# A change to a kernel

A Trainium2 kernel in Tile. Each change is traced through the code before it is run; then its result is given, and at the end why.

## The inputs

From the reference program:

~~~python
kernel_name = 'mk_prb_d2_jaxref_r8_9703f1'
~~~

The reference program's inputs, by name, type and shape:

~~~text
L0_attn_x: float32 [4, 256, 512]
L0_attn_Wq_d: float32 [512, 12]
L0_attn_bq_d: float32 [12]
L0_attn_W_qk: float32 [12, 128]
L0_attn_b_qk: float32 [128]
L0_attn_Wkv_d: float32 [512, 4]
L0_attn_bkv_d: float32 [4]
L0_attn_Wv_u: float32 [4, 512]
L0_attn_bv_u: float32 [512]
L0_attn_Wo: float32 [512, 512]
L0_attn_bo: float32 [512]
L0_ffn_W_gate: float16 [1792, 512]
L0_ffn_W_up: float16 [1792, 512]
L0_ffn_W_down: float16 [512, 1792]
L1_attn_in_proj_w: float32 [512, 2048]
L1_attn_conv_w: float32 [1024, 4]
L1_attn_conv_b: float32 [1024]
L1_attn_x_proj_w: float32 [64, 1024]
L1_attn_dt_proj_w: float32 [1024, 32]
L1_attn_dt_bias: float32 [1024]
L1_attn_A_log: float32 [1024, 16]
L1_attn_D_param: float32 [1024]
L1_attn_out_proj_w: float32 [512, 1024]
L1_attn_dt_ln_w: float32 [32]
L1_attn_B_ln_w: float32 [16]
L1_attn_C_ln_w: float32 [16]
L1_ffn_base_W: float32 [512, 512]
L1_ffn_router_W: float32 [8, 512]
L1_ffn_lora_A: float32 [8, 512, 16]
L1_ffn_lora_B: float32 [8, 16, 512]
~~~

## The kernel

This version passes the check below. Parts that the changes do not touch are left out, as marked.

~~~python
from contextlib import ExitStack
import concourse.bass as bass
import concourse.tile as tile
from concourse import mybir
from concourse._compat import with_exitstack
F16 = mybir.dt.float16
F32 = mybir.dt.float32
F32R = mybir.dt.float32r
AF = mybir.ActivationFunctionType
ALU = mybir.AluOpType
AX = mybir.AxisListType
PSUM = bass.MemoryType.PSUM
DRAM = bass.MemoryType.DRAM
P = 128
B, S, D = 4, 256, 512
T = B * S
NTB = T // P
HC = D // P
NH, KVL, QL = 32, 4, 12
M = 1792
MC = M // P
DIN, NST, KC, RK = 1024, 16, 4, 32
DC = DIN // P
NE, LR = 8, 16
NG = 4
NB = P // NG
LN_EPS = 1e-5
RMS_EPS = 1e-6
C_ID, C_REP, C_MK, C_MQ, C_REV, C_BLK, C_END = 0, 128, 256, 260, 264, 280, 344
V_CW, V_CB, V_DB, V_AL, V_D, V_END = 0, 4, 5, 6, 22, 23
# ... lines 31 to 55 left out
):
    nc = tc.nc
    mm = nc.tensor.matmul
    ctx.enter_context(tc.manual_schedule())
    keep = ctx.enter_context(tc.tile_pool(name="keep", bufs=1))
    x = keep.tile([P, NTB, D], F32, name="x")
    cst = keep.tile([P, C_END], F32, name="cst")
    def load_block(tb, eng):
        eng.dma_start(x[:, tb, :], x_d[tb * P : (tb + 1) * P, :])
    load_block(0, nc.scalar)
    nc.sync.dma_start(cst, cst_d)
    load_block(1, nc.scalar)
    load_block(2, nc.sync)
    load_block(3, nc.sync)
    ident = cst[:, C_ID : C_ID + P]
    rep = cst[:, C_REP : C_REP + P]
    eps = keep.tile([P, 3], F32, name="eps")
    nc.vector.memset(eps[:, 0:1], LN_EPS)
    nc.vector.memset(eps[:, 1:2], RMS_EPS)
    nc.vector.memset(eps[:, 2:3], -1.0)
    l0 = ctx.enter_context(ExitStack())
    psmm = ctx.enter_context(tc.tile_pool(name="psmm", bufs=3, space=PSUM))
    ps0 = ExitStack()
    pssc = ps0.enter_context(tc.tile_pool(name="pssc", bufs=2, space=PSUM))
    psav = ps0.enter_context(tc.tile_pool(name="psav", bufs=1, space=PSUM))
    att = ExitStack()
    ap1 = att.enter_context(tc.tile_pool(name="att", bufs=1, side="right"))
    wlat = ap1.tile([P, HC, 40], F32, name="wlat")
    nc.sync.dma_start(wlat[:, :, 0:32], wlat_d[:, :, 0:32])
    nc.sync.dma_start(wlat[:, :, 32:40], wlat_d[:, :, QL : QL + 8])
    wqk = ap1.tile([QL, 1 + 2 * P], F32, name="wqk")
    nc.sync.dma_start(wqk, wqk_d)
    blat = ap1.tile([P, 3], F32, name="blat")
    nc.sync.dma_start(blat, blat_d)
    mat = l0.enter_context(tc.tile_pool(name="mat", bufs=1))
    m_att = mat.tile([P, 2, D], F32, name="m_att")
    live = {}
    fold = ExitStack()
    make = fold.enter_context(tc.tile_pool(name="fold", bufs=1))
    bo = mat.tile([1, D + P], F32, name="bo")
    idh = ident.rearrange("p (g h r) -> p g h r", g=4, h=4)
    zq = make.tile([P, 4, 4 + P], F32, name="zq")
    nc.gpsimd.memset(zq, 0.0)
    zs = make.tile([40, 4, P], F32, name="zs")
    nc.gpsimd.memset(zs, 0.0)
    zz = make.tile([40, S], F32, name="zz")
    nc.gpsimd.memset(zz, 0.0)
    selq = ap1.tile([P, 4, 4 + P], F32R, name="selq")
    selk = ap1.tile([40, 4, P], F32R, name="selk")
    ks = ap1.tile([40, S], F32R, name="ks")
    mask = ap1.tile([P, 8], F32, name="mask")
    zk = ap1.tile([P, NTB, 56], F32, name="zk")
    nc.gpsimd.memset(zk, 0.0)
    mpl2 = []
    for i in range(2):
        t = ap1.tile([P, 2, 4, 32], F32, name=f"mpl{i}")
        nc.gpsimd.memset(t, 0.0)
        mpl2.append(t)
    def selections():
        zh = zq[:, :, 4:].rearrange("p g (h r) -> p g h r", h=4)
        for r in (0, 8):
            nc.gpsimd.tensor_copy(zh[:, :, :, r : r + 4], idh[:, :, :, 0:4])
        nc.gpsimd.tensor_copy(selq, zq)
        for h4 in range(4):
            for k in range(2):
                nc.gpsimd.tensor_copy(
                    zs[32 * k : 32 * k + 8, h4, 32 * h4 + 8 * k : 32 * h4 + 8 * k + 8].rearrange(
                        "p (a r) -> p a r", a=2
                    ),
                    ident[32 * k : 32 * k + 8, 32 * k : 32 * k + 4].unsqueeze(1)
                    .to_broadcast([8, 2, 4]),
                )
            nc.gpsimd.tensor_copy(
                zs[0:8, h4, 32 * h4 + 16 : 32 * h4 + 24], ident[0:8, 4:5].to_broadcast([8, 8])
            )
        nc.gpsimd.tensor_copy(selk, zs)
        nc.gpsimd.tensor_copy(ks, zz)
    def masks():
        nc.vector.tensor_reduce(
            mask, ident.rearrange("p (h r) -> p r h", h=4)[:, 16:24, :], AX.X, ALU.add
        )
        nc.vector.tensor_scalar_mul(mask, mask, -1.0)
    def fold_load():
        live["wvt"] = ffn.tile([P, 4, P], F32, tag="g", name="wvt", bufs=2)
        nc.sync.dma_start(live["wvt"], wvt_d)
        live["wo"] = ap1.tile([P, 4, D], F32, tag="pe", name="wo", bufs=2)
        nc.sync.dma_start(live["wo"], wo_d)
        nc.sync.dma_start(bo, bo_d)
    def fold_att(hf):
        wvt, wo = live["wvt"], live["wo"]
        pm = psmm.tile([P, D], F32, tag="mm", name="pm")
        for c in range(2):
            mm(pm, lhsT=wvt[:, 2 * hf + c, :], rhs=wo[:, 2 * hf + c, :],
               start=(c == 0), stop=(c == 1 and hf == 1))
        if hf == 0:
            mm(pm, lhsT=bo[:, D : D + P], rhs=bo[:, 0:D], start=False, stop=True)
        nc.scalar.copy(m_att[:, hf, :], pm)
    tok = {}
    def ln_begin(th):
        tok[th] = (
            ap1.tile([P, HC, 512], F32, tag="pe", name="xnT", bufs=2),
            tuple(ffn.tile([P, HC, 512], F32R, tag=f"x{n}", name=f"x{n}") for n in ("hi", "lo")),
            ap1.tile([P, 4, 2], F32, tag="ln_mv", name="mv"),
            ap1.tile([P, 4], F32, tag="ln_rs", name="rs"),
        )
    def ln_stats(th, i):
        mv = tok[th][2]
        st = ap1.tile([P, 6], F32, tag="ln_st", name="st", bufs=2)
        nc.vector.bn_stats(st, x[:, 4 * th + i, :])
        nc.vector.bn_aggr(mv[:, i, :], st)
    def ln_root(th, i, n):
        mv, rs = tok[th][2:]
        nc.scalar.activation(rs[:, i : i + n], mv[:, i : i + n, 1], AF.Sqrt, bias=eps[:, 0:1])
    def ln_scale(th, i, n):
        mv, rs = tok[th][2:]
        nc.vector.reciprocal(rs[:, i : i + n], rs[:, i : i + n])
        for k in range(i, i + n):
            xn = ap1.tile([P, D], F32, tag="ln_xn", name="xn", bufs=2)
            nc.vector.tensor_scalar(
                xn, x[:, 4 * th + k, :], mv[:, k, 0:1], rs[:, k : k + 1], ALU.subtract, ALU.mult
            )
            tok[th, k] = xn
    def ln_turn(th, i):
        xnT, (hi, lo) = tok[th][:2]
        pt = psmm.tile([P, HC, P], F32, tag="mm", name="pt")
        for hc in range(HC):
            nc.tensor.transpose(pt[:, hc, :], tok[th, i][:, hc * P : (hc + 1) * P], ident)
        w = slice(i * P, (i + 1) * P)
        nc.scalar.copy(hi[:, :, w], pt)
        nc.scalar.copy(xnT[:, :, w], pt)
        tok[th, i] = pt
    def ln_rest(th, i):
        hi, lo = tok[th][1]
        w = slice(i * P, (i + 1) * P)
        nc.vector.tensor_tensor(lo[:, :, w], tok[th, i], hi[:, :, w].bitcast(F32), ALU.subtract)
    qs, kms = {}, {}
    def latents(b):
        xnT = tok[b // 2][0][:, :, b % 2 * S : (b % 2 + 1) * S]
        pl = psmm.tile([P, 2, S], F32, tag="mm", name="pl")
        for hc in range(HC):
            mm(pl[:40, 0, :], lhsT=wlat[:, hc, :], rhs=xnT[:, hc, :],
               start=(hc == 0), stop=(hc == HC - 1))
        kT = ap1.tile([8, S], F32, tag="kT", name="kT")
        nc.scalar.activation(kT, pl[32:40, 0, :], AF.Identity, bias=blat[32:40, 2:3])
        nc.scalar.copy(ks[0:8, :], kT)
        nc.vector.tensor_tensor(ks[32:40, :], kT, ks[0:8, :].bitcast(F32), ALU.subtract)
        cq = ap1.tile([P, 512], F32, tag="rd", name="cq")[:QL, 0:S]
# ... lines 203 to 205 left out
        km = ap1.tile([P, 4, S], F32R, tag="km", name="km", bufs=2)
        for h in range(2):
            p = psmm.tile([P, 2, S], F32, tag="mm", name="pkm")
            for i in range(2):
                mm(p[:, i, :], lhsT=selk[:, 2 * h + i, :], rhs=ks, start=True, stop=True)
            (nc.scalar.copy if h else nc.vector.tensor_copy)(km[:, 2 * h : 2 * h + 2, :], p)
        kms[b] = km
        yield
        pq = psmm.tile([P, 2, S], F32, tag="mm", name="pq")
        q8 = ap1.tile([P, 2, S], F32, tag="q8", name="q8")
        for hf in range(2):
            mm(pq[:, hf, :], lhsT=wqk[:, 1 + hf * P : 1 + (hf + 1) * P], rhs=cq,
               start=True, stop=True)
        for hf in range(2):
            nc.vector.tensor_scalar(
                q8[:, hf, :], pq[:, hf, :], blat[:, hf : hf + 1], 1.0 / KVL**0.5,
                ALU.add, ALU.mult,
            )
        part = [ap1.tile([P, 2, S], F32R, tag=f"q{n}", name=f"q{n}") for n in ("hi", "lo")]
        nc.scalar.copy(part[0], q8)
        nc.vector.tensor_tensor(part[1], q8, part[0].bitcast(F32), ALU.subtract)
        yield
        pz = psmm.tile([P, 2, 8], F32, tag="mm", name="pz")
# ... lines 229 to 232 left out
        qg = ap1.tile([P, 4, 2, S], F32R, tag="qg", name="qg", bufs=2)
        qs[b] = qg
        for gq in range(4):
            p = psmm.tile([P, 2, S], F32, tag="mm", name="pqg")
            for hf in range(2):
                for k in range(2):
                    mm(p[:, hf, :], lhsT=selq[:, gq, 4 - 4 * k : 4 - 4 * k + P],
                       rhs=part[k][:, hf, :], start=(k == 0), stop=(k == 1))
            (nc.scalar.copy if gq % 2 else nc.vector.tensor_copy)(qg[:, gq], p)
            yield
    def scores_max(b, j):
        gq, hf, qb = j // 4, j // 2 % 2, j % 2
        sc = pssc.tile([P, 2, 512], F32, tag="sc", name="sc")
        for hp in range(2):
            mm(sc[:, hp, :], lhsT=qs[b][:, gq, hf, qb * P : (qb + 1) * P],
               rhs=kms[b][:, 2 * hp : 2 * hp + 2, :], start=True, stop=True)
        nc.vector.tensor_reduce(
            mpl2[b % 2][:, qb, :, 16 + 2 * gq + hf].rearrange("p (a i) -> p a i", a=2),
            sc.rearrange("p a (i k) -> p a i k", i=2), AX.X, ALU.max,
        )
    def put_max(b):
        pm = psmm.tile([P, S], F32, tag="mm", name="pmT")
# ... lines 255 to 267 left out
    def attend(b, k, t):
        c, h4 = k // 4, k % 4
        if t == 0:
            pes[b, k] = ap1.tile([P, 4, 512], F32, tag="pe", name="pe", bufs=2)
        sc = pssc.tile([P, 2, 512], F32, tag="sc", name="scT")
        for j in range(2):
            mm(sc[:, j, :], lhsT=kms[b][:, h4, c * P : (c + 1) * P], rhs=qs[b][:, 2 * t + j],
               start=True, stop=True)
        nc.scalar.activation(pes[b, k][:, 2 * t : 2 * t + 2, :], sc, AF.Exp)
    def weigh(b, k):
        c, h4 = k // 4, k % 4
        if k == 0:
            avs[b] = psav.tile([P, 2, S], F32, tag="av", name="av")
        for gq in range(4):
            mm(avs[b][32 * gq : 32 * gq + 32].rearrange("p a b -> p (a b)"),
               lhsT=zk[:, 2 * b + c, 24 - 8 * h4 : 56 - 8 * h4], rhs=pes[b, k][:, gq, :],
               start=(c == 0 and h4 == 0), stop=(c == 1 and h4 == 3))
    def normalize(b, ff):
        o8 = ap1.tile([P, 2, S], F32, tag="q8", name="o8")
        nc.scalar.copy(o8, avs[b])
        go(ff, 3)
        pd = psmm.tile([P, 2, S], F32, tag="mm", name="pden")
        mm(pd.rearrange("p a b -> p (a b)"), lhsT=rep, rhs=o8.rearrange("p a b -> p (a b)"),
           start=True, stop=True)
        rd = ap1.tile([P, 2, S], F32, tag="rd", name="rd")
# ... lines 293 to 302 left out
    NW = 2 * MC
    def load_w(i):
        if i < 2 * NW:
            t = ffn.tile([P, HC, P], F32R, tag="wgu", name="wgu", bufs=5)
            nc.gpsimd.dma_start(t, wgu_d[i % NW // 2, :, i % 2])
            wgus[i] = t
    def gate_up(th):
        hi, lo = hids[th]
        xs = tok[th][1]
        for m in range(MC):
            for k in range(2):
# ... lines 314 to 317 left out
                ps = psmm.tile([P, 512], F32, tag="mm", name="pg" if k == 0 else "pu")
# ... lines 319 to 324 left out
                if k == 0:
                    g = ffn.tile([P, 512], F32, tag="g", name="g", bufs=2)
# ... lines 327 to 333 left out
    def down(th, i):
        tb = 4 * th + i
        po = psmm.tile([P, D], F32, tag="mm", name="po")
# ... lines 337 to 340 left out
        for m in range(MC):
            for j in range(2):
                mm(po, lhsT=hids[th][j][:, m, i * P : (i + 1) * P], rhs=wd[:, m, :],
                   start=False, stop=(m == MC - 1 and j == 1))
            if m < MC - 1 or th:
                yield
        nc.vector.tensor_tensor(x[:, tb, :], x[:, tb, :], po, ALU.add)
        yield
    def go(gen, n=1000):
        for _ in range(n):
            if next(gen, 1) == 1:
                break
    def hidden(th):
        o8ns[th] = hid.tile([P, 2, 512], F32, tag="o8n", name="o8n")
        hids[th] = tuple(
            hid.tile([P, MC, 512], F32R, tag=f"h{n}", name=f"h{n}") for n in ("hi", "lo")
        )
    def attention(b, ff, after, first, step, side=()):
# ... lines 359 to 380 left out
    ffn = att.enter_context(tc.tile_pool(name="ffn", bufs=1, side="right"))
# ... lines 382 to 403 left out
    hid = l0.enter_context(tc.tile_pool(name="hid", bufs=1))
    wd = hid.tile([P, MC, D], F32R, name="wd")
# ... lines 406 to 412 left out
    for j in range(16):
        scores_max(0, j)
        if j in (4, 8):
            fold_att(j // 8)
            go(ff, 1)
        else:
            go(ff, 2 if j % 3 else 1)
        if j % 2 == 1:
            go(second, 1)
    go(second)
    attention(0, ff, True, 8, 4)
    attention(1, ff, False, 8, 2, [(ln_begin, 1)] + [(ln_stats, 1, i) for i in range(4)]
              + [(ln_root, 1, 0, 4), (ln_scale, 1, 0, 2)])
# ... lines 426 to 447 left out
    ff = gate_up(1)
    attention(2, ff, True, 10, 4)
    attention(3, ff, False, 10, 4)
    go(ff)
    att.close()
    ps0.close()
    w1 = ctx.enter_context(tc.tile_pool(name="w1", bufs=1, side="right"))
    psx = ctx.enter_context(tc.tile_pool(name="psx", bufs=1, space=PSUM))
    psy = ctx.enter_context(tc.tile_pool(name="psy", bufs=1, space=PSUM))
    psb = ctx.enter_context(tc.tile_pool(name="psb", bufs=1, space=PSUM))
    scr = ctx.enter_context(tc.tile_pool(name="scr", bufs=4, space=DRAM))
    HALF = DC // 2
    NP = DC // 2
    NU = NST // NG
    PER = DC * NU
    xns, xcs, nrms, dts, szs, crows = {}, {}, {}, {}, {}, {}
    def weights(d, c0):
        t = w1.tile([P, 2, HC, P], F32, tag="w_in", name="w_in", bufs=3)
        nc.sync.dma_start(t, d[:, c0 : c0 + 2])
        return t
    w_of = {}
    w_of["x", 0, 0] = weights(inx_d, 0)
    vec = w1.tile([P, DC, V_END], F32, name="vec")
    nc.sync.dma_start(vec, vec_d)
    w_of["x", 0, 1] = weights(inx_d, 2)
    xpw = w1.tile([P, DC, 64], F32, name="xpw")
    nc.sync.dma_start(xpw, xp_d)
    lnw = w1.tile([64, 1], F32, name="lnw")
    nc.sync.dma_start(lnw, lnw_d)
    dtw = w1.tile([RK, DIN], F32, name="dtw")
    nc.sync.dma_start(dtw, dtw_d)
    w_of["x", 0, 2] = weights(inx_d, 4)
    al = w1.tile([P, DC, NG, NST], F32, tag="u", name="al")
    for n in range(NG):
        for k in range(NG):
            nc.sync.dma_start(
                al[n * NB : (n + 1) * NB, :, k, :],
                vec_d[k * NB : (k + 1) * NB, :, V_AL : V_AL + NST],
            )
    aneg = w1.tile([P, DC, NG, NU], F32, name="aneg")
    stack = w1.tile([P, NB], F32, name="stack")
    bcsel = w1.tile([64, 2, NU, P], F32, name="bcsel")
    nc.vector.tensor_copy(
        bcsel.rearrange("p k g (n j) -> p (k g n) j", n=NG),
        ident[0:64, RK : RK + 2 * NST].unsqueeze(2).to_broadcast([64, 2 * NST, NB]),
    )
    nc.vector.tensor_reduce(stack, ident.rearrange("p (n j) -> p j n", n=NG), AX.X, ALU.add)
    dgs = w1.tile([P, DC, P], F32, name="dgs")
    pads = []
    for i in range(2):
        t = w1.tile([P, 2, KC - 1 + S], F32, name=f"pad{i}")
        nc.gpsimd.memset(t[:, :, 0 : KC - 1], 0.0)
        pads.append(t)
    decay = []
    def decay_tile(pool):
        t = pool.tile([P, NG, S], F32, name=f"decay{len(decay)}")
        nc.gpsimd.memset(t[:, :, 0:1], 0.0)
        decay.append(t)
    decay_tile(w1)
    ysum = psy.tile([P, S], F32, name="ysum")
    brow = [psb.tile([P, 2, S], F32, name=f"brow{i}") for i in range(2)]
    def odd(b):
        return act if b % 2 else w1
    def exp_set():
        nc.scalar.preload_act_table_set("natural_log_exp_and_others")
    def inv_root(out, v, e):
        nc.scalar.activation(out, v, AF.Ln, bias=e)
        nc.scalar.activation(out, out, AF.Exp, scale=-0.5)
    def norm_stats(b):
        mv = w1.tile([P, 2, 2], F32, tag="mv1", name="mv1", bufs=2)
        for i in range(2):
            st = w1.tile([P, 6], F32, tag="st1", name="st1", bufs=2)
            nc.vector.bn_stats(st, x[:, 2 * b + i, :])
            nc.vector.bn_aggr(mv[:, i, :], st)
        rs = w1.tile([P, 2], F32, tag="rsn", name="rsn", bufs=2)
        inv_root(rs, mv[:, :, 1], eps[:, 0:1])
        live["ln", b] = mv, rs
    def norm_scale(b):
        mv, rs = live["ln", b]
        sh = w1.tile([P, 2], F32, tag="sh1", name="sh1", bufs=2)
        nc.vector.scalar_tensor_tensor(sh, mv[:, :, 0], -1.0, rs, ALU.mult, ALU.mult)
        out = []
        for i in range(2):
            t = w1.tile([P, D], F32, tag="xnt", name="xnt", bufs=2)
            nc.scalar.activation(t, x[:, 2 * b + i, :], AF.Identity, bias=sh[:, i : i + 1],
                                 scale=rs[:, i : i + 1])
            out.append(t)
        live["xnt", b] = out
    def norm_turn(b, i):
        pt = psmm.tile([P, HC, P], F32, tag="mm", name="pt")
        for hc in range(HC):
            nc.tensor.transpose(pt[:, hc, :], live["xnt", b][i][:, hc * P : (hc + 1) * P], ident)
        live["pt", b, i] = pt
    def norm_copy(b, i):
        if i == 0:
            xns[b] = odd(b).tile([P, HC, S], F32, tag="xn1T", name="xn1T")
        nc.scalar.copy(xns[b][:, :, i * P : (i + 1) * P], live["pt", b, i])
    def px_mm(b, p, i):
        if i == 0:
            live["px", b, p] = psmm.tile([P, 2, S], F32, tag="mm", name="px")
        w, px = w_of["x", b, p], live["px", b, p]
        for hc in range(HC):
            mm(px[:, i, :], lhsT=w[:, i, hc, :], rhs=xns[b][:, hc, :],
               start=(hc == 0), stop=(hc == HC - 1))
    def conv_in(b, p):
        px = live["px", b, p]
        if p == 0:
            xcs[b] = (act if b % 3 else w1).tile([P, DC, S], F32, tag=f"xc{b % 3}", name="xc")
        nc.scalar.copy(pads[p % 2][:, :, KC - 1 :], px)
        for i in range(2):
            v = vec[:, 2 * p + i, :]
            nc.scalar.activation(xcs[b][:, 2 * p + 1, :] if i else px[:, 0, :], px[:, i, :],
                                 AF.Identity, bias=v[:, V_CB : V_CB + 1],
                                 scale=v[:, V_CW + KC - 1 : V_CW + KC])
        tp = w1.tile([P, KC - 1, S], F32, tag="tap", name="tap")
        for k in range(KC - 1):
            nc.scalar.activation(tp[:, k, :], pads[p % 2][:, 1, k : k + S], AF.Identity,
                                 scale=vec[:, 2 * p + 1, V_CW + k : V_CW + k + 1])
        live["tap"] = tp
    def conv_taps(b, p):
        px, c = live["px", b, p], 2 * p
        for k in range(KC - 1):
            nc.vector.scalar_tensor_tensor(
                px[:, 0, :] if k < KC - 2 else xcs[b][:, c, :], pads[p % 2][:, 0, k : k + S],
                vec[:, c, V_CW + k : V_CW + k + 1], px[:, 0, :], ALU.mult, ALU.add,
            )
        xc = xcs[b][:, c + 1, :]
        for k in range(KC - 1):
            nc.gpsimd.tensor_tensor(xc, xc, live["tap"][:, k, :], ALU.add)
    def conv_silu(b, z=None):
        nc.scalar.activation(xcs[b], xcs[b], AF.Silu)
        if z is not None:
            gate_silu(*z)
        else:
            exp_set()
    def pp_mm(b, h):
        if h == 0:
            live["pp"] = psmm.tile([P, 2, S], F32, tag="mm", name="pp")
        for c in range(h * HALF, (h + 1) * HALF):
            mm(live["pp"][:64, 0, :], lhsT=xpw[:, c, :], rhs=xcs[b][:, c, :],
               start=(c == 0), stop=(c == DC - 1))
    def pp_square(b):
        pp = live["pp"]
        sq = w1.tile([64, S], F32, tag="sq", name="sq")
        nc.scalar.activation(sq, pp[:64, 0, :], AF.Square)
        mm(pp[:64, 1, :], lhsT=cst[:64, C_BLK : C_BLK + 64], rhs=sq, start=True, stop=True)
        live["rs"] = w1.tile([64, S], F32, tag="sq", name="rs1")
        inv_root(live["rs"], pp[:64, 1, :], eps[:64, 1:2])
    def pp_norm(b):
        rs = live["rs"]
        nrms[b] = w1.tile([64, S], F32, tag="nrm", name="nrm")
        nc.vector.scalar_tensor_tensor(
            nrms[b], live["pp"][:64, 0, :], lnw[:, 0:1], rs, ALU.mult, ALU.mult
        )
    def b_rows(b, i):
        for g in (2 * i, 2 * i + 1):
            mm(brow[i][:, g % 2, :], lhsT=bcsel[:, 0, g, :], rhs=nrms[b], start=True, stop=True)
    def c_rows(b, i):
        pc = psmm.tile([P, 2, S], F32, tag="mm", name="pcr")
        for j in range(2):
            mm(pc[:, j, :], lhsT=bcsel[:, 1, 2 * i + j, :], rhs=nrms[b], start=True, stop=True)
        if i == 0:
            crows[b] = odd(b).tile([P, NU, S], F32, tag="cr", name="cr")
        nc.scalar.copy(crows[b][:, 2 * i : 2 * i + 2, :], pc)
    def step_in(b, h, q):
        if q == 0:
            dts[b, h] = odd(h).tile([P, HALF, S], F32, tag="dt", name="dt")
            live["u"] = w1.tile([P, HALF, S], F32, tag="u", name="u")
        pd = psmm.tile([P, 2, S], F32, tag="mm", name="pdt")
        for i in range(2):
            c = h * HALF + 2 * q + i
            mm(pd[:, i, :], lhsT=dtw[:, c * P : (c + 1) * P], rhs=nrms[b][0:RK, :],
               start=True, stop=True)
        for i in range(2):
            j = 2 * q + i
            db = vec[:, h * HALF + j, V_DB : V_DB + 1]
            nc.scalar.activation(live["u"][:, j, :], pd[:, i, :], AF.Abs, bias=db)
            nc.scalar.activation(dts[b, h][:, j, :], pd[:, i, :], AF.Relu, bias=db)
    def step_exp(b, h, q=slice(0, 4)):
        if q.start == 0:
            live["lw"] = w1.tile([P, HALF, S], F32, tag="lw", name="lw")
            live["e"] = w1.tile([P, HALF, S], F32, tag="e", name="e")
        u, w, e = (live[n][:, q, :] for n in ("u", "lw", "e"))
        nc.scalar.activation(u, u, AF.Exp, scale=-1.0)
        nc.scalar.activation(w, u, AF.Identity, bias=1.0)
        nc.scalar.activation(e, w, AF.Identity, bias=eps[:, 2:3])
        nc.scalar.activation(w, w, AF.Ln)
    def step_out(b, h, q, k):
        s = slice(2 * q, 2 * q + 2)
        e, dt = live["e"][:, s, :], dts[b, h][:, s, :]
        if k == 0:
            nc.gpsimd.tensor_tensor(e, live["u"][:, s, :], e, ALU.subtract)
        elif k == 1:
            nc.gpsimd.tensor_tensor(e, e, live["lw"][:, s, :], ALU.add)
        else:
            nc.gpsimd.tensor_tensor(dt, dt, e, ALU.add)
            send("dt", b, 2 * h + q, dt)
    def step_x(b, p):
        du = w1.tile([P, 2, S], F32, tag="xnt", name="du", bufs=2)
        q = 2 * (p % (NP // 2))
        nc.gpsimd.tensor_tensor(
            du, dts[b, p // (NP // 2)][:, q : q + 2, :], xcs[b][:, 2 * p : 2 * p + 2, :], ALU.mult
        )
        send("du", b, p, du)
    def send(n, b, p, t):
        live[n, b, p] = scr.tile([2, P, S], F32, tag=n, name=f"{n}d")
        nc.sync.dma_start(live[n, b, p].rearrange("c p t -> p c t"), t)
    def spread(n, b, c):
        t = w1.tile([P, NG, S], F32, tag=f"{n}s", name=f"{n}s", bufs=2)
        src = live[n, b, c // 2][c % 2].rearrange("(k j) t -> j k t", k=NG)
        for i in range(NG):
            nc.sync.dma_start(t[i * NB : (i + 1) * NB], src)
        live[n + "s", b, c] = t
    def pz_mm(b, p, i):
        if i == 0:
            live["pz", b, p] = psmm.tile([P, 2, S], F32, tag="mm", name="pz1")
        w, pz = w_of["z", b, p], live["pz", b, p]
        for hc in range(HC):
            mm(pz[:, i, :], lhsT=w[:, i, hc, :], rhs=xns[b][:, hc, :],
               start=(hc == 0), stop=(hc == HC - 1))
    def gate_silu(b, *ps):
        for p in ps:
            szs[b, p] = act.tile([P, 2, S], F32, tag="sz", name="sz", bufs=4)
            nc.scalar.activation(szs[b, p], live["pz", b, p], AF.Silu)
        exp_set()
    def decays(u):
        b, c, g = u // PER, u % PER // NU, u % NU
        da = decay[u % len(decay)]
        for k in range(NG):
            nc.scalar.activation(da[:, k, 1:], live["dts", b, c][:, k, 1:], AF.Exp,
                                 scale=aneg[:, c, k, g : g + 1])
    def scan_in(u):
        b, c, g = u // PER, u % PER // NU, u % NU
        bx = psx.tile([P, NG, S], F32, tag="bx", name="bx")
        nc.vector.tensor_tensor(
            bx, brow[g // 2][:, g % 2, :].unsqueeze(1).to_broadcast([P, NG, S]), live["dus", b, c], ALU.mult
        )
        live["bx"] = bx
    def scan(u, parts=1):
        b, c, g = u // PER, u % PER // NU, u % NU
        da, bx = decay[u % len(decay)], live["bx"]
        h = act.tile([P, NG, S], F32, tag="h", name="h", bufs=2)
        hc = act.tile([P, NG, S], F32, tag="hc", name="hc", bufs=3)
        for k in range(parts):
            n = slice(k * NG // parts, (k + 1) * NG // parts)
            nc.vector.tensor_tensor_scan(
                h[:, n].rearrange("p n t -> p (n t)"), da[:, n].rearrange("p n t -> p (n t)"),
                bx[:, n].rearrange("p n t -> p (n t)"), 0.0, ALU.mult, ALU.add,
            )
            nc.gpsimd.tensor_tensor(
                hc[:, n], h[:, n],
                crows[b][:, g, :].unsqueeze(1).to_broadcast([P, NG // parts, S]), ALU.mult,
            )
        live["hc", u] = hc
    def states_sum(u):
        b, c, g = u // PER, u % PER // NU, u % NU
        hc = live.pop(("hc", u))
        if g == 0:
            mm(ysum, lhsT=dgs[:, c, :], rhs=xcs[b][:, c, :], start=True, stop=False)
        for k in range(NG):
            mm(ysum[k * NB : (k + 1) * NB, :], lhsT=stack, rhs=hc[:, k, :],
               start=False, stop=(g == NU - 1))
    def close_chunk(b, c):
        nc.vector.tensor_tensor(
            xcs[b][:, c, :], ysum, szs[b, c // 2][:, c % 2, :], ALU.mult
        )
    def router(b, i):
        if i == 0:
            live["ml"] = act.tile([P, 2, NE + P], F32, tag="ml", name="ml")
        pr = psmm.tile([P, NE + P], F32, tag="mm", name="pr")
        for hc in range(HC):
            mm(pr, lhsT=xns[b][:, hc, i * P : (i + 1) * P], rhs=rl[:, hc, :],
               start=(hc == 0), stop=(hc == HC - 1))
        nc.scalar.copy(live["ml"][:, i, :], pr)
    m1 = w1.tile([P, 2], F32, name="m1")
    b2 = w1.tile([P, 2], F32, name="b2")
    ex = w1.tile([P, 2, NE], F32, name="ex")
    sel2 = w1.tile([P, 2, NE], F32, name="sel2")
    rev = cst[:, C_REV : C_REV + 2 * NE].rearrange("p (i e) -> p i e", e=NE)
    def over(v):
        return v.unsqueeze(2).to_broadcast([P, 2, NE])
    def first_of(out, tmp, val, top):
        nc.vector.tensor_reduce(top, val, AX.X, ALU.max)
        nc.vector.tensor_tensor(tmp, val, over(top), ALU.is_equal)
        nc.vector.tensor_tensor(tmp, tmp, rev, ALU.mult)
        nc.vector.tensor_reduce(m1, tmp, AX.X, ALU.max)
        nc.vector.tensor_tensor(out, tmp, over(m1), ALU.is_equal)
    def route_exp(b):
        lg = live["ml"][:, :, 0:NE]
        nc.vector.tensor_reduce(m1, lg, AX.X, ALU.max)
        nc.vector.tensor_tensor(ex, lg, over(m1), ALU.subtract)
        nc.scalar.activation(ex, ex, AF.Exp)
    def route(b):
        w = psx.tile([P, NG, S], F32, tag="bx", name="w")
        m2 = w[:, 0, 0:2]
        sel, best, tmp = (
            w[:, k, 0 : 2 * NE].rearrange("p (i e) -> p i e", e=NE) for k in (1, 2, 3)
        )
        first_of(sel, sel, ex, m2)
        nc.vector.scalar_tensor_tensor(best, sel, -4.0, ex, ALU.mult, ALU.add)
        first_of(sel2, tmp, best, b2)
        nc.vector.tensor_tensor(sel, sel, sel2, ALU.add)
        nc.vector.tensor_tensor(sel, sel, ex, ALU.mult)
        nc.vector.tensor_tensor(m2, m2, b2, ALU.add)
        nc.vector.reciprocal(b2, m2)
        nc.vector.scalar_tensor_tensor(sel, sel, 2.0, over(b2), ALU.mult, ALU.mult)
        mid = act.tile([P, 2, NE, LR], F32, tag="mid", name="mid")
        for i in range(2):
            nc.vector.tensor_tensor(
                mid[:, i], live["ml"][:, i, NE:].rearrange("p (e r) -> p e r", r=LR),
                sel[:, i, :].unsqueeze(2).to_broadcast([P, NE, LR]), ALU.mult,
            )
        live["mid"] = mid
    def expert_turn(b):
        pt = psmm.tile([P, S], F32, tag="mm", name="pt1")
        for i in range(2):
            nc.tensor.transpose(
                pt[:, i * P : (i + 1) * P], live["mid"][:, i].rearrange("p e r -> p (e r)"), ident
            )
        live["mt"] = act.tile([P, S], F32, tag="mt", name="mt")
        nc.scalar.copy(live["mt"], pt)
    def dense(b, i, k):
        if k == 0:
            live["po", b, i] = psmm.tile([P, D], F32, tag="mm", name="po1")
        for hc in (2 * k, 2 * k + 1):
            mm(live["po", b, i], lhsT=xns[b][:, hc, i * P : (i + 1) * P], rhs=bw[:, hc, :],
               start=(hc == 0), stop=False)
    def expert_out(b, i):
        mm(live["po", b, i], lhsT=live["mt"][:, i * P : (i + 1) * P], rhs=lb,
           start=False, stop=False)
    def out_mm(b, i, c):
        mm(live["po", b, i], lhsT=xcs[b][:, c, i * P : (i + 1) * P], rhs=ow[:, c, :],
           start=False, stop=(c == DC - 1))
    def out_x(b, i):
        tb = 2 * b + i
        nc.vector.tensor_tensor(x[:, tb, :], x[:, tb, :], live.pop(("po", b, i)), ALU.add)
        nc.sync.dma_start(out_d[tb * P : (tb + 1) * P, :], x[:, tb, :])
    def load_x(b, p):
        w_of["x", b, p] = weights(inx_d, 2 * p)
    def load_z(b, p):
        w_of["z", b, p] = weights(inz_d, 2 * p)
# ... lines 789 to 797 left out
    for p in range(NP):
# ... lines 799 to 802 left out
        if p == 0:
            load_x(0, 3)
            for c in range(DC):
                nc.gpsimd.tensor_scalar(
                    dgs[:, c, :], ident, vec[:, c, V_D : V_D + 1], 1.0, ALU.mult, ALU.mult
                )
        elif p < 3:
# ... lines 810 to 812 left out
    go(ff, 14)
    for n in range(NG):
        w = slice(n * NB, (n + 1) * NB)
        nc.scalar.activation(
            aneg[w], al[w].rearrange("p c k (g n) -> p c k g n", n=NG)[:, :, :, :, n], AF.Exp
        )
    nc.gpsimd.tensor_scalar(aneg, aneg, -1.0, 1.0, ALU.mult, ALU.mult)
    pp_mm(0, 0)
    pp_mm(0, 1)
# ... lines 822 to 824 left out
    for q in range(2):
        step_in(0, 0, q)
        step_exp(0, 0, slice(2 * q, 2 * q + 2))
        for k in range(3):
            step_out(0, 0, q, k)
        step_x(0, q)
        spread("dt", 0, q)
        spread("du", 0, q)
    b_rows(0, 0)
    c_rows(0, 0)
    go(ff, 4 * (MC + 2) - 35)
    scan_in(0)
    l0.close()
    act = ctx.enter_context(tc.tile_pool(name="act", bufs=1))
    decay_tile(act)
    decay_tile(act)
    bw = act.tile([P, HC, D], F32, name="bw")
    rl = act.tile([P, HC, NE + P], F32, name="rl")
    lb = act.tile([P, D], F32, name="lb")
    ow = act.tile([P, DC, D], F32, name="ow")
# ... lines 845 to 849 left out
    def put(b, s, f, *a):
        at.setdefault(b * PER + s, []).append((f, a))
    def put_late(b, s, f, *a):
        late_at.setdefault(b * PER + s, []).append((f, a))
    for b in range(B):
        nxt = b + 1
        if b:
            put(b, 0, b_rows, b, 1)
            put(b, 0, spread, "du", b, 1)
            for c in range(DC):
                put(b, c // 2, out_mm, b - 1, 1, c)
            put(b, 5, out_x, b - 1, 1)
            put(b, 4, dense, b - 1, 0, 0)
            put(b, 5, dense, b - 1, 0, 1)
# ... lines 864 to 866 left out
            put(b, 15, out_x, b - 1, 0)
        else:
            for p in range(2):
                for i in range(2):
                    put(b, 2 * p + i, pz_mm, b, p, i)
        put(b, 0 if b else 4, gate_silu, b, 0, 1)
        put(b, 1, step_in, b, 1, 0)
        put(b, 2, step_in, b, 1, 1)
        put(b, 3, step_exp, b, 1)
        for q in range(2):
            for k in range(3):
                put(b, 5 + 3 * q + k, step_out, b, 1, q, k)
        for p in (2, 3):
# ... lines 880 to 890 left out
        if nxt < B:
# ... lines 892 to 909 left out
            put(b, 22, step_in, nxt, 0, 1)
            put(b, 22, c_rows, nxt, 0)
            put(b, 23, step_exp, nxt, 0)
            put(b, 23, c_rows, nxt, 1)
            for q in range(2):
                for k in range(3):
# ... lines 916 to 919 left out
            put(b, 30, step_x, nxt, 1)
            put(b, 30, b_rows, nxt, 0)
            put(b, 31, spread, "dt", nxt, 1)
            put(b, 23, load_z, nxt, 0)
            put(b, 25, load_z, nxt, 1)
            for k, u in enumerate((27, 28, 29, 31)):
                put(b, u, pz_mm, nxt, k // 2, k % 2)
            put(b, 16, router, b, 0)
            put(b, 20, router, b, 1)
            put(b, 22, route_exp, b)
            put(b, 23, route, b)
            put(b, 24, expert_turn, b)
            put(b, 25, dense, b, 1, 0)
            put(b, 26, dense, b, 1, 1)
            put(b, 27, expert_out, b, 1)
        else:
            put(b, 6, router, b, 0)
            put(b, 7, router, b, 1)
            put(b, 9, route_exp, b)
            put(b, 10, route, b)
            put(b, 12, expert_turn, b)
            put(b, 17, dense, b, 0, 0)
            put(b, 18, dense, b, 0, 1)
            put(b, 18, expert_out, b, 0)
            put(b, 20, dense, b, 1, 0)
            put(b, 21, dense, b, 1, 1)
            put(b, 21, expert_out, b, 1)
    total = B * PER
    late = []
    decays(0)
    decays(1)
    b_rows(0, 1)
    c_rows(0, 1)
    for u in range(total + 2):
        if u + 2 < total:
            decays(u + 2)
        for f, a in at.get(u, ()):
            f(*a)
        if u < total:
            if u:
                scan_in(u)
        last = u - 2
        if last >= 0 and last % NU == NU - 1:
            c = last % PER // NU
            close_chunk(last // PER, c)
            if last // PER == B - 1:
                late.append(c)
        if u < total:
            scan(u, 1 if u < total - 1 else 4)
            if u == 0:
                go(ff)
        for f, a in late_at.get(u, ()):
            f(*a)
        if late and u >= total - PER + 22:
            c = late.pop(0)
            for i in range(2):
                out_mm(B - 1, i, c)
        if 1 <= u <= total:
            states_sum(u - 1)
    for i in range(2):
        for c in late:
            out_mm(B - 1, i, c)
        out_x(B - 1, i)
def _layout(i):
    import numpy as np
    def f32(shape):
        return np.zeros(shape, np.float32)
    def chunked(w, n=P):
        return w.reshape(-1, n, w.shape[1]).transpose(1, 0, 2)
    row = np.arange(P)
    hh, r, h4 = row // 8, row % 8, (row // 8) % 4
# ... lines 991 to 996 left out
    cst[:, C_REV : C_REV + 2 * NE] = np.tile(np.arange(NE, 0, -1), 2)[None, :]
# ... lines 998 to 1027 left out
    )
    lora_a = i["L1_ffn_lora_A"].transpose(1, 0, 2).reshape(D, NE * LR)
    return {
        "x": i["L0_attn_x"].reshape(T, D),
        "cst": cst,
# ... lines 1033 to 1050 left out
        "rl": chunked(np.concatenate([i["L1_ffn_router_W"].T, lora_a], axis=1)),
        "lb": i["L1_ffn_lora_B"].reshape(NE * LR, D),
    }
def kernel(**inputs):
# ... lines 1055 to 1060 left out
    for name, a in laid.items():
        a = np.ascontiguousarray(a)
        arrays[f"in_{name}"] = a
        args.append(
            nc.dram_tensor(f"in_{name}", a.shape, mybir.dt.from_np(a.dtype), kind="ExternalInput").ap()
        )
    args.append(nc.dram_tensor("out_0", (T, D), F32, kind="ExternalOutput").ap())
    with tile.TileContext(nc) as tc:
        block_kernel(tc, *args)
    r = run_bass_kernel_spmd(nc, [arrays], core_ids=[0])
    return r.results[0]["out_0"].reshape(B, S, D)
~~~

## The check

Each version is built for the chip and then run in the instruction-level simulator with its race detector on. The run must end, and the outputs must be finite and agree with the reference within bounds. A version can fail by a data race, a semaphore race, a deadlock, NaN or inf, wrong values, a read of memory that it has not written, or a refusal by the build. The simulator fills memory that was never written with NaN and refuses most reads of bytes that still belong to an earlier tile. Tile gives a tile its slot at its first write; tiles of one tag take their slots in the order in which the code first writes them, while other ready work may be reordered; a deadlock over slots is found when the kernel is built.

## Change 1, to the kernel above

~~~diff
--- before.py
+++ after.py
@@ -69,10 +69,12 @@
     load_block(3, nc.sync)
     ident = cst[:, C_ID : C_ID + P]
     rep = cst[:, C_REP : C_REP + P]
-    eps = keep.tile([P, 3], F32, name="eps")
+    eps = keep.tile([P, 4], F32, name="eps")
     nc.vector.memset(eps[:, 0:1], LN_EPS)
     nc.vector.memset(eps[:, 1:2], RMS_EPS)
     nc.vector.memset(eps[:, 2:3], -1.0)
+    nc.vector.memset(eps[:, 3:4], 0.0)
+    zero = eps[:, 3:4]
     l0 = ctx.enter_context(ExitStack())
     psmm = ctx.enter_context(tc.tile_pool(name="psmm", bufs=3, space=PSUM))
     ps0 = ExitStack()
@@ -504,8 +506,10 @@
         nc.gpsimd.memset(t[:, :, 0:1], 0.0)
         decay.append(t)
     decay_tile(w1)
-    ysum = psy.tile([P, S], F32, name="ysum")
     brow = [psb.tile([P, 2, S], F32, name=f"brow{i}") for i in range(2)]
+    ysum = brow[1][:, 1, :]
+    dhalf = psy.tile([P, 2, S], F32, name="dhalf")
+    nc.vector.memset(dhalf[:, :, 0:1], 0.0)
     def odd(b):
         return act if b % 2 else w1
     def exp_set():
@@ -600,15 +604,21 @@
             nrms[b], live["pp"][:64, 0, :], lnw[:, 0:1], rs, ALU.mult, ALU.mult
         )
     def b_rows(b, i):
-        for g in (2 * i, 2 * i + 1):
+        for g in ((0, 1), (2,))[i]:
             mm(brow[i][:, g % 2, :], lhsT=bcsel[:, 0, g, :], rhs=nrms[b], start=True, stop=True)
     def c_rows(b, i):
         pc = psmm.tile([P, 2, S], F32, tag="mm", name="pcr")
-        for j in range(2):
-            mm(pc[:, j, :], lhsT=bcsel[:, 1, 2 * i + j, :], rhs=nrms[b], start=True, stop=True)
+        n = 1 if i == 2 else 2
+        for j in range(n):
+            mm(pc[:, j, :], lhsT=bcsel[:, 0, NU - 1, :] if i == 2 else bcsel[:, 1, 2 * i + j, :],
+               rhs=nrms[b], start=True, stop=True)
         if i == 0:
             crows[b] = odd(b).tile([P, NU, S], F32, tag="cr", name="cr")
-        nc.scalar.copy(crows[b][:, 2 * i : 2 * i + 2, :], pc)
+        if i == 2:
+            live["b3"] = w1.tile([P, S], F32, tag="b3", name="b3")
+            nc.scalar.copy(live["b3"], pc[:, 0, :])
+        else:
+            nc.scalar.copy(crows[b][:, 2 * i : 2 * i + 2, :], pc)
     def step_in(b, h, q):
         if q == 0:
             dts[b, h] = odd(h).tile([P, HALF, S], F32, tag="dt", name="dt")
@@ -667,38 +677,66 @@
                start=(hc == 0), stop=(hc == HC - 1))
     def gate_silu(b, *ps):
         for p in ps:
-            szs[b, p] = act.tile([P, 2, S], F32, tag="sz", name="sz", bufs=4)
+            szs[b, p] = act.tile([P, 2, S], F32, tag="sz", name="sz", bufs=3)
             nc.scalar.activation(szs[b, p], live["pz", b, p], AF.Silu)
         exp_set()
-    def decays(u):
-        b, c, g = u // PER, u % PER // NU, u % NU
-        da = decay[u % len(decay)]
-        for k in range(NG):
-            nc.scalar.activation(da[:, k, 1:], live["dts", b, c][:, k, 1:], AF.Exp,
-                                 scale=aneg[:, c, k, g : g + 1])
+    def place(u):
+        return u // PER, u % PER // NU, u % NU
+    def apart(u):
+        return u % NU == NU - 1
+    def decays(u, half=0):
+        b, c, g = place(u)
+        da = decay[g] if g < NU - 1 else dhalf
+        if half:
+            da = live["bx"] = psx.tile([P, NG, S], F32, tag="bx", name="dlast")[:, 0:2]
+            nc.scalar.copy(da[:, 1, 0:1], zero)
+        for k in range(NG) if g < NU - 1 else range(2):
+            nc.scalar.activation(da[:, k, 1:], live["dts", b, c][:, k + 2 * half, 1:], AF.Exp,
+                                 scale=aneg[:, c, k + 2 * half, g : g + 1])
     def scan_in(u):
-        b, c, g = u // PER, u % PER // NU, u % NU
+        b, c, g = place(u)
+        if apart(u):
+            bx = live["bx", u] = act.tile([P, NG, S], F32, tag="bxs", name="bxs")
+            nc.gpsimd.tensor_tensor(
+                bx, live["b3"].unsqueeze(1).to_broadcast([P, NG, S]), live["dus", b, c],
+                ALU.mult,
+            )
+            return
         bx = psx.tile([P, NG, S], F32, tag="bx", name="bx")
         nc.vector.tensor_tensor(
             bx, brow[g // 2][:, g % 2, :].unsqueeze(1).to_broadcast([P, NG, S]), live["dus", b, c], ALU.mult
         )
         live["bx"] = bx
-    def scan(u, parts=1):
-        b, c, g = u // PER, u % PER // NU, u % NU
-        da, bx = decay[u % len(decay)], live["bx"]
-        h = act.tile([P, NG, S], F32, tag="h", name="h", bufs=2)
-        hc = act.tile([P, NG, S], F32, tag="hc", name="hc", bufs=3)
+    def recur(h, da, bx):
+        nc.vector.tensor_tensor_scan(
+            h.rearrange("p n t -> p (n t)"), da.rearrange("p n t -> p (n t)"),
+            bx.rearrange("p n t -> p (n t)"), 0.0, ALU.mult, ALU.add,
+        )
+    def outputs(u, n):
+        b, c, g = place(u)
+        hc, h = live["hc", u], live["h"]
+        nc.gpsimd.tensor_tensor(
+            hc[:, n], h[:, n],
+            crows[b][:, g, :].unsqueeze(1).to_broadcast([P, n.stop - n.start, S]), ALU.mult,
+        )
+    def scan(u, half=0, parts=1):
+        if not half:
+            live["h"] = act.tile([P, NG, S], F32, tag="h", name="h", bufs=2)
+            live["hc", u] = act.tile([P, NG, S], F32, tag="hc", name="hc", bufs=3)
+        h = live["h"]
+        if not apart(u):
+            recur(h, decay[u % NU], live["bx"])
+            outputs(u, slice(0, NG))
+            return
+        da, bx = live["bx"] if half else dhalf, live["bx", u]
         for k in range(parts):
-            n = slice(k * NG // parts, (k + 1) * NG // parts)
-            nc.vector.tensor_tensor_scan(
-                h[:, n].rearrange("p n t -> p (n t)"), da[:, n].rearrange("p n t -> p (n t)"),
-                bx[:, n].rearrange("p n t -> p (n t)"), 0.0, ALU.mult, ALU.add,
-            )
-            nc.gpsimd.tensor_tensor(
-                hc[:, n], h[:, n],
-                crows[b][:, g, :].unsqueeze(1).to_broadcast([P, NG // parts, S]), ALU.mult,
-            )
-        live["hc", u] = hc
+            n = slice(k * 2 // parts, (k + 1) * 2 // parts)
+            m = slice(n.start + 2 * half, n.stop + 2 * half)
+            recur(h[:, m], da[:, n], bx[:, m])
+            if parts > 1:
+                outputs(u, m)
+        if half and parts == 1:
+            outputs(u, slice(0, NG))
     def states_sum(u):
         b, c, g = u // PER, u % PER // NU, u % NU
         hc = live.pop(("hc", u))
@@ -751,7 +789,7 @@
         nc.vector.tensor_tensor(m2, m2, b2, ALU.add)
         nc.vector.reciprocal(b2, m2)
         nc.vector.scalar_tensor_tensor(sel, sel, 2.0, over(b2), ALU.mult, ALU.mult)
-        mid = act.tile([P, 2, NE, LR], F32, tag="mid", name="mid")
+        mid = act.tile([P, 2, NE, LR], F32, tag="mt", name="mid")
         for i in range(2):
             nc.vector.tensor_tensor(
                 mid[:, i], live["ml"][:, i, NE:].rearrange("p (e r) -> p e r", r=LR),
@@ -854,7 +892,7 @@
     for b in range(B):
         nxt = b + 1
         if b:
-            put(b, 0, b_rows, b, 1)
+            put(b, 1, b_rows, b, 1)
             put(b, 0, spread, "du", b, 1)
             for c in range(DC):
                 put(b, c // 2, out_mm, b - 1, 1, c)
@@ -870,6 +908,8 @@
                 for i in range(2):
                     put(b, 2 * p + i, pz_mm, b, p, i)
         put(b, 0 if b else 4, gate_silu, b, 0, 1)
+        if b:
+            put(b, 0, c_rows, b, 2)
         put(b, 1, step_in, b, 1, 0)
         put(b, 2, step_in, b, 1, 1)
         put(b, 3, step_exp, b, 1)
@@ -927,8 +967,8 @@
             put(b, 16, router, b, 0)
             put(b, 20, router, b, 1)
             put(b, 22, route_exp, b)
-            put(b, 23, route, b)
-            put(b, 24, expert_turn, b)
+            put(b, 24, route, b)
+            put(b, 25, expert_turn, b)
             put(b, 25, dense, b, 1, 0)
             put(b, 26, dense, b, 1, 1)
             put(b, 27, expert_out, b, 1)
@@ -945,19 +985,28 @@
             put(b, 21, dense, b, 1, 1)
             put(b, 21, expert_out, b, 1)
     total = B * PER
-    late = []
+    late, held = [], []
     decays(0)
     decays(1)
     b_rows(0, 1)
     c_rows(0, 1)
+    c_rows(0, 2)
     for u in range(total + 2):
+        parts = 1 if u < total - 1 else 2
+        if u < total and apart(u):
+            decays(u, 1)
+            scan(u, 0, parts)
         if u + 2 < total:
             decays(u + 2)
         for f, a in at.get(u, ()):
             f(*a)
-        if u < total:
-            if u:
-                scan_in(u)
+        if u and u < total and not apart(u):
+            scan_in(u)
+        if u + 2 < total and apart(u + 2):
+            scan_in(u + 2)
+        for v in held:
+            states_sum(v)
+        held = []
         last = u - 2
         if last >= 0 and last % NU == NU - 1:
             c = last % PER // NU
@@ -965,7 +1014,7 @@
             if last // PER == B - 1:
                 late.append(c)
         if u < total:
-            scan(u, 1 if u < total - 1 else 4)
+            scan(u, apart(u), parts)
             if u == 0:
                 go(ff)
         for f, a in late_at.get(u, ()):
@@ -975,7 +1024,10 @@
             for i in range(2):
                 out_mm(B - 1, i, c)
         if 1 <= u <= total:
-            states_sum(u - 1)
+            if (u + 1) % NU == 2 and u < total:
+                held.append(u - 1)
+            else:
+                states_sum(u - 1)
     for i in range(2):
         for c in late:
             out_mm(B - 1, i, c)
~~~

### Trace

1. The hunks in order.
- `eps` grows to [P, 4]; column 3 is set to 0.0 and named `zero`.
- `ysum` becomes `brow[1][:, 1, :]`; `psy` now holds `dhalf` [P, 2, S], column 0 of both planes set to zero.
- `b_rows(b, 1)` writes only g = 2.
- `c_rows(b, 2)` makes the g = 3 B row and copies it to the new SBUF tile `b3` in `w1`.
- `sz` goes from 4 slots to 3.
- `decays`, `scan_in`, `scan` treat g = 3 apart: `dhalf`, `dlast` (tag "bx", `psx`), `bxs` (`act`, one slot).
- `mid` moves from tag "mid" to tag "mt" in `act`.
- `put` times move: `b_rows` 0 to 1, `c_rows(b, 2)` at 0, `route` 24, `expert_turn` 25.
- The main loop is reordered, with a `held` list.

2. PSUM space. `psmm` 3 banks, `psx` [P, 4, 256] fp32 = 4 KiB = 2 banks, `dhalf` 2 KiB = 1 bank, `brow` 2 banks: 8, as before. `dlast` is allocated at the full "bx" size, so the tag stays at 2 banks. SBUF: `b3` adds 1 KiB, `bxs` adds 4 KiB, `sz` drops 2 KiB, `mid` drops 1 KiB; the total cannot be formed from the printed lines.

3. Does `ysum` sharing a bank with `brow[1][:, 0, :]` break the accumulation? The Trainium skill, "PSUM — Partial Sum Buffer", states that a matmul with the first flag clears the written-bits of the whole bank on the 32-partition quadrants it writes, not the data. `states_sum` with g = 0 clears them and leaves the g = 2 row intact for `scan_in`. The danger is `b_rows(b, 1)` with `start=True` inside an open group. At u = 32 (slot 0 of b = 1), `states_sum(31)` closes the group: (32 + 1) % 4 = 1, so it is not held. At u = 33, `b_rows(1, 1)` is issued in the `at` list. `states_sum(32)` is held because (33 + 1) % 4 = 2, and runs at u = 34. `b_rows` thus falls between two groups, and `close_chunk` at u = 33 reads data that `b_rows` does not write. For b = 0, `b_rows(0, 1)` precedes the loop. The move from slot 0 to slot 1 closes this.

4. Operands. `nc.gpsimd.tensor_tensor(bx, live["b3"]..., live["dus", b, c])` reads and writes SBUF only. `recur(h[:, m], da[:, n], bx[:, m])` has `da` in PSUM and `bxs` in SBUF, so there is one PSUM input. For g < 3, `decay[g]` is SBUF and `live["bx"]` is PSUM. The three `decay_tile` calls give `decay[0..2]`. The ScalarE writes into `dhalf` and `dlast` are fp32. All are legal.

5. Who writes `dlast` before the scan reads it? `decays(u, 1)` writes `nc.scalar.copy(da[:, 1, 0:1], zero)` and `da[:, k, 1:]` for k = 0, 1. Nothing writes `da[:, 0, 0]` under the name `dlast`. At u = 3, `scan(3, True, 1)` takes `da = live["bx"]` (precedence gives `live["bx"] if half else dhalf`), n = 0:2, and reads `da[:, 0:2]` flattened, including element [0, 0]. Those bytes were last written by `scan_in(2)` as the earlier tile `bx` in the same slot. The value would be multiplied by the initial 0.0, but the simulator refuses a read of bytes that belong to an earlier tile. `dhalf` has no such gap: `memset(dhalf[:, :, 0:1], 0.0)` covers both planes. If the kernel builds, the run fails here by a stale read at u = 3.

6. Slot order of "bx". `scan_in(2)`, `scan(2)`, `dlast` at u = 3, `scan(3, True)`, `scan_in(4)`: each tile's last read precedes the next tile's first write. `route` at slot 24 is not apart: its `w` comes after `dlast(23)` is read and before `scan_in(24)`. At slot 23 it would have sat between the `dlast` write and its read, which explains the move. For b = 3, slot 10 is not apart either, so `w` again fits between two tiles.

7. `mid` on tag "mt". `act` is opened with `bufs=1`, and neither `mid = act.tile(..., tag="mt", name="mid")` nor `live["mt"] = act.tile([P, S], F32, tag="mt", name="mt")` gives `bufs`, so there is one slot of 1 KiB. In `expert_turn`, both `nc.tensor.transpose(pt[...], live["mid"][:, i]...)` read `mid` into `pt`, and then `nc.scalar.copy(live["mt"], pt)` is the first write of `mt`. `mid` is released before that copy, so no cycle arises within one batch. Across batches, `mid(1)` is written at u = 56 and needs `mt(0)` released. `expert_out(0, 1)` is at u = 27. `expert_out(b - 1, 0)` is not printed in the `if b:` block; lines 864 to 866 lie between `dense` at slot 5 and `out_x(b - 1, 0)` at slot 15. `out_x(0, 0)` at u = 47 pops the `po` tile that `expert_out` uses, so that read is traced before u = 47. For b = 3, `route` is at slot 10 (u = 106), and `mt(2)` must be released by then. The slot of `expert_out(2, 0)` is left out, so this place is not decided by printed lines.

8. `sz` with 3 slots. `gate_silu(b, 0, 1)` at slot 0 writes two tiles. At u = 32 the last tile of b = 0 (p = 3) is still live until `close_chunk(0, 7)` at u = 33; p = 2 was last read by `close_chunk(0, 5)` at u = 25. That makes 3 live tiles, which fits. The times for p = 2, 3 are in lines 880 to 890 and in the `conv_silu` calls, which are left out. p = 3 needs p = 0 released, which happens at `close_chunk` of c = 1, slot 9. A `gate_silu` placed earlier would wait on ScalarE ahead of later `decays`; the printed lines do not show its slot.

9. "hc" with 3 slots and `held`. At u = 3, `scan(3, 0)` names `hc(3)`, first written by `outputs` in `scan(3, True)`. By then `states_sum(0)` and `states_sum(1)` ran at u = 2, so only `hc(2)` and `hc(3)` are live. At u = 5, `close_chunk` reads `ysum`, `hc(4)` is held and `hc(5)` is written. At u = 6 the held sum precedes `scan(6)`. At most 3 tiles are live. At u = 127, parts = 2, m = 0:1 and 1:2, then 2:3 and 3:4, which covers all four planes.

10. `b3` and `bxs`. `c_rows(0, 2)` precedes `scan_in(3)` at u = 1. The last read of `b3(0)` is `scan_in(31)` at u = 29; `c_rows(1, 2)` at u = 32 precedes `scan_in(35)` at u = 33. `bxs(3)` is read at u = 3, and `bxs(7)` is written at u = 5. `decays(7)` rewrites `dhalf` at u = 5, after `scan(3, 0)`. One slot suffices for each of them.

11. Weighing. A slot deadlock or a space refusal would be met at build, ahead of the run; steps 2, 7 and 8 leave these possible, but the printed lines do not show them. The read of `dlast[:, 0, 0]` in step 5 is certain on every schedule, at u = 3 of b = 0, since the only zero written is `da[:, 1, 0:1]`. The forecast is a refused read of bytes still held by the earlier `bx` tile.

Verdict before the run: it reads memory that it has not written, or goes out of bounds (chance of passing: 5 in 100).

### Result

The version read memory that it had not written, or went out of bounds.

~~~text
RuntimeError: Attempt to read data for psum tensor dlast_2757 (id: 273) accessed memory that's potentially conflicting with
  - bx_2742 (line 705, id: 272)
~~~

## Trying a fix

Step 5 found this fault: `dlast_2757` (id 273) is the half tile from `decays(u, 1)`, and `bx_2742` (id 272, line 705) is the `scan_in` tile whose bytes the unwritten `da[:, 0, 0]` still holds. The repair is to zero column 0 of both planes.

~~~diff
--- before.py
+++ after.py
@@ -690,5 +690,6 @@
         if half:
             da = live["bx"] = psx.tile([P, NG, S], F32, tag="bx", name="dlast")[:, 0:2]
-            nc.scalar.copy(da[:, 1, 0:1], zero)
+            for k in range(2):
+                nc.scalar.copy(da[:, k, 0:1], zero)
         for k in range(NG) if g < NU - 1 else range(2):
             nc.scalar.activation(da[:, k, 1:], live["dts", b, c][:, k + 2 * half, 1:], AF.Exp,
~~~

With both column zeros written, the two planes of `dlast` are complete before the scan flattens them, also for u = 127 with two parts. No space is added, only one small ScalarE write per half tile. The build already passed its slot order. The remaining risk is a later fault hidden by this early stop: the shared bank of `ysum`. Chance of passing: 87 in 100.

The patched version passed the check.

The run confirms that `dlast` lacked only the write to `da[:, 0, 0]`, and that no second fault that the check can see lay behind it; the patched version was not run on a chip. The patch cures the fault: the loop writes column 0 of both planes. It gives up no part of the change and adds one ScalarE write per half tile. `dhalf` already has both zeros, so no other place needs mending.

## Why change 1 failed

The rule that decides the case is the check's own: most reads of bytes still held by an earlier tile are refused, and here it does not help that the value only meets the initial `0.0`. Before the change, `memset(t[:, :, 0:1], 0.0)` in `decay_tile` protected these reads, on tiles that keep their memory.

By the code, the stale element is the scan's first multiplier and meets the initial `0.0`, and it holds a finite product of `brow` and `dus`, so on a chip the result would likely be unchanged (not run): only the checker objects.

The trace in hindsight. Step 5 decided it, with the right cause. Steps 7 and 8 rested on left-out lines, and step 2 left the SBUF total unformed. The first run settles all three: the failing version was built, so there was no slot deadlock on "mt" or "sz" and no space refusal. The patched version changes only the zero writes and passes, so the `ysum` bank sharing of step 3 and the slot orders of steps 6, 9 and 10 hold in the simulator as parts of the whole; no run tested them alone. The trace named no second fault, and none showed.

To carry over. When a new tile takes over a shared tag's slot and is filled in pieces (a zero column plus `1:` slices), list every element that the reader's flattened view covers and find a write under the new tile's name for each, including an element that is only multiplied by zero.
